# Accumulating the second-layer partial sums in the output by DMA, and splitting every late tile into high and low halves with the high half shared between ScalarE and VectorE

A Trainium2 kernel in raw Bass, reviewed for correctness before it was run.

## The reference

~~~python
import numpy as np
import jax
import jax.numpy as jnp
def _softmax(x, axis=-1):
    return jax.nn.softmax(x, axis=axis)
def _gelu(x):
    return jax.nn.gelu(x, approximate=True)
def _silu(x):
    return jax.nn.silu(x)
def _sigmoid(x):
    return jax.nn.sigmoid(x)
def _layernorm(x, axis=-1, eps=1e-05):
    m = jnp.mean(x, axis=axis, keepdims=True)
    v = jnp.var(x, axis=axis, keepdims=True)
    return (x - m) / jnp.sqrt(v + eps)
def _scatter_add(tgt, idx, src, axis=0):
    return tgt.at[idx].add(src)
def _segment_sum(src, seg, n):
    return jax.ops.segment_sum(src, seg, n)
kernel_name = 'mk_adj_preln_d2_adj_r2_4e5a16'
def setup_inputs(seed: int=0):
    np.random.seed(seed)
    _w = jnp.asarray
    def _rec_inputs():
        import jax
        import jax.numpy as jnp
        _gk = jax.random.key(seed)
        x = -0.000929 + 1 * jax.random.normal(jax.random.fold_in(_gk, 1), (8192, 128), jnp.float32)
        _w = (1.0 + jnp.arange(8192, dtype=jnp.float32)) ** (-0.5)
        _w = _w / _w.mean()
        _pij = jnp.clip(0.000488281 * _w[:, None] * _w[None, :], 0.0, 1.0)
        _a = jax.random.uniform(jax.random.fold_in(_gk, 2), (8192, 8192)) < _pij
        _a = jnp.logical_or(_a, jnp.eye(8192, dtype=bool))
        _af = _a.astype(jnp.float32)
        _af = _af * jax.random.uniform(jax.random.fold_in(_gk, 3), (8192, 8192), jnp.float32, 0.05, 1)
        adj = _af
        return (x, adj)
    x, adj = _rec_inputs()
    def _L0_gnn_setup():
        import jax, jax.numpy as jnp
        import numpy as np
        CUTOFF = 0.5
        key = jax.random.key(seed)
        k_z, k_d, k_w, k_mu, k_sg = jax.random.split(key, 5)
        N, D_IN, D_OUT = (4096, 128, 128)
        z = jax.random.normal(k_z, (N, D_IN), dtype=jnp.float32)
        dist_matrix = jax.random.uniform(k_d, (N, N), dtype=jnp.float32)
        W = jax.random.normal(k_w, (D_IN, D_OUT), dtype=jnp.float32)
        B = jnp.zeros((D_OUT,), dtype=jnp.float32)
        mu = jax.random.normal(k_mu, (1,), dtype=jnp.float32)
        sigma = jax.random.normal(k_sg, (1,), dtype=jnp.float32)
        return {'z': z, 'dist_matrix': dist_matrix, 'W': W, 'B': B, 'mu': mu, 'sigma': sigma}
    _L0_gnn_all = _L0_gnn_setup()
    _L0_gnn_in = {k: v for k, v in _L0_gnn_all.items() if k in ('W', 'B', 'mu', 'sigma')}
    del _L0_gnn_all
    def _L1_gnn_setup():
        import jax, jax.numpy as jnp
        import numpy as np
        N = 4096
        C_IN = 128
        C_OUT = 128
        key = jax.random.key(seed)
        k1, k2, k3, k4 = jax.random.split(key, 4)
        x = jax.random.normal(k1, (N, C_IN), dtype=jnp.float32)
        adj = jax.random.uniform(k2, (N, N), dtype=jnp.float32)
        mask = jax.random.uniform(k3, (N, N), dtype=jnp.float32)
        W = jax.random.normal(k4, (C_OUT, C_IN), dtype=jnp.float32) * (1.0 / np.sqrt(C_IN))
        return {'x': x, 'adj': adj, 'mask': mask, 'W': W}
    _L1_gnn_all = _L1_gnn_setup()
    _L1_gnn_in = {k: v for k, v in _L1_gnn_all.items() if k in ('W',)}
    del _L1_gnn_all
    return {'x': x, 'adj': adj, 'L0_gnn_W': _L0_gnn_in['W'], 'L0_gnn_B': _L0_gnn_in['B'], 'L0_gnn_mu': _L0_gnn_in['mu'], 'L0_gnn_sigma': _L0_gnn_in['sigma'], 'L1_gnn_W': _L1_gnn_in['W']}
def reference(x, adj, L0_gnn_W, L0_gnn_B, L0_gnn_mu, L0_gnn_sigma, L1_gnn_W):
    import jax
    import jax.numpy as jnp
    def _L0_gnn_ref(z, dist_matrix, W, B, mu, sigma):
        import jax, jax.numpy as jnp
        import numpy as np
        CUTOFF = 0.5
        N = dist_matrix.shape[0]
        h = z @ W + B
        mask = (dist_matrix < CUTOFF) & ~jnp.eye(N, dtype=bool)
        r = jnp.where(mask, dist_matrix, 1.0)
        sens = jnp.exp(-(1.0 / r - 1.0 / mu[0]) ** 2 / (2.0 * sigma[0] ** 2))
        S = jnp.where(mask, sens, 0.0)
        return S @ h
    def _L1_gnn_ref(x, adj, mask, W):
        import jax, jax.numpy as jnp
        import numpy as np
        N = 4096
        C_IN = 128
        C_OUT = 128
        n = adj.shape[0]
        adj_eff = adj * mask + jnp.eye(n, dtype=adj.dtype)
        h = jnp.einsum('nc,oc->no', x, W)
        return jnp.matmul(adj_eff, h)
    h = jnp.maximum(_layernorm(x, axis=-1), 0.0)
    x = x + _L0_gnn_ref(h, adj, L0_gnn_W, L0_gnn_B, L0_gnn_mu, L0_gnn_sigma)
    h = jnp.maximum(_layernorm(x, axis=-1), 0.0)
    x = x + _L1_gnn_ref(h, adj, adj, L1_gnn_W)
    return x
_drawn_inputs = setup_inputs
def setup_inputs(seed=0):
    import zlib
    import numpy as np
    out = dict(_drawn_inputs(seed))
    spreads = {'L0_gnn_B': (0.0, 0.8)}
    factors = {'L0_gnn_W': 7.581}
    for name, (base, spread) in spreads.items():
        noise = np.random.default_rng([zlib.crc32(name.encode()), seed]).standard_normal(out[name].shape)
        drawn = base * np.exp(spread * noise) if base else spread * noise
        out[name] = jnp.asarray(drawn.astype(out[name].dtype))
    for name, factor in factors.items():
        out[name] = (out[name] * factor).astype(out[name].dtype)
    return out
~~~

## The kernel before

This version passed the check below.

~~~python
from contextlib import ExitStack
import concourse.bass as bass
from concourse import mybir
ALU = mybir.AluOpType
ACT = mybir.ActivationFunctionType
F32 = mybir.dt.float32
F32R = mybir.dt.float32r
P = 128
D = 128
N = 8192
CHUNK = 512
NC = N // CHUNK
G = CHUNK // P
TILE = G * CHUNK
A_RING = 8
S_RING = 7
XA_RING = 4
LN_EPS = 1e-5
CUTOFF = 0.5
TINY = 2.0 ** -60
QUOTA = [0, 10] + [12] * 13
S_STEPS = NC * NC
H2_STEP = 6
TAIL = 3
OPEN = 4
LAST = S_STEPS - NC
DENSE_RING = 3
DENSE_SLOT = LAST % S_RING
SPLIT_STEP = {10: 3, 11: 3, 13: 5, 12: 7, 14: 12, 15: 16}
SPLIT_AT = {i: [J for J in SPLIT_STEP if SPLIT_STEP[J] == i] for i in SPLIT_STEP.values()}
SPLIT_ORDER = list(SPLIT_STEP)
EVAC = 3
STEAL = 0.5
class Chain:
    def __init__(self, row, sources, final):
        self.row, self.sources, self.final = row, sources, final
class Item:
    def __init__(self, row, source, chain, step):
        self.row, self.source, self.chain, self.step = row, source, chain, step
        self.own = chain is None
def slots_of(c):
    if c == 1:
        n = QUOTA[1]
        first = H2_STEP - 1
        return [first + k * (NC - first) // n for k in range(n)]
    if c < NC - 1:
        n = QUOTA[c]
        return [(2 * k + 1) * NC // (2 * n) for k in range(n)]
    n = NC * NC - 2 * NC + 1 - sum(QUOTA) - TAIL
    return [(2 * k + 1) * NC // (2 * n) for k in range(n)] + [NC + k for k in range(TAIL)]
def next_chain(c, places, done):
    found = None
    late = c == 1 or places[0] >= H2_STEP
    limit = c if late and c < NC - 1 else c - 1
    for row in range(NC):
        if row == c or row == c - 1 and not late:
            continue
        left = [J for J in range(limit) if (row, J) not in done]
        if not left:
            continue
        key = -(STEAL * (row > c) + 1 / len(left)), -row if row < c else row
        if found is None or key > found[0]:
            found = key, row, left
    return found
def make_plan():
    done, chains, items, order = set(), [], [], [list(range(NC))]
    for c in range(1, NC):
        places = slots_of(c)
        own = [J for J in range(c) if (c, J) not in done][-len(places):]
        steps = sorted({i for i in places if i < NC})
        own_at = {steps[(2 * k + 1) * len(steps) // (2 * len(own))]: J for k, J in enumerate(own)}
        own_at.pop(max(own_at))
        own_at[NC - 1 if NC - 1 in steps else steps[-1]] = own[-1]
        if c == NC - 1:
            own_at = {J: J for J in own}
        done.update((c, J) for J in own)
        free, picked, taken = [], [], set()
        for i in places:
            if i in own_at and i not in taken:
                taken.add(i)
                picked.append((i, c, own_at[i], None))
            else:
                free.append(i)
        while free:
            _, row, left = next_chain(c, free, done)
            left = left[:len(free)]
            chain = Chain(row, left, False)
            chains.append(chain)
            done.update((row, J) for J in left)
            picked += [(i, row, J, chain) for i, J in zip(free, left)]
            free = free[len(left):]
        rest = iter(J for J in range(NC) if J not in own)
        order.append([own_at[i] if i in own_at else next(rest) for i in range(NC)])
        picked.sort(key=lambda p: p[0])
        if c == NC - 1:
            for i in steps:
                here = [n for n, p in enumerate(picked) if p[0] == i]
                own_here = [n for n in here if picked[n][3] is None]
                if own_here:
                    picked.insert(here[len(here) // 2], picked.pop(own_here[0]))
        items += [Item(row, J, chain, c * NC + i) for i, row, J, chain in picked]
    ends = [Chain(row, [J for J in range(NC) if (row, J) not in done], True) for row in range(NC)]
    chains += ends
    tail = [(ch, ch.sources[0]) for ch in ends[:OPEN]] + [(ch, ch.sources[1]) for ch in ends[:OPEN]]
    tail += [(ch, J) for ch in ends[OPEN:] for J in ch.sources]
    items += [Item(ch.row, J, ch, S_STEPS + TAIL + k) for k, (ch, J) in enumerate(tail)]
    for k, ch in enumerate(chains):
        ch.index = k
        ch.bank = (k - len(chains) + NC) % OPEN if ch.final else k % 2
    return chains, items, order
CHAINS, ITEMS, ORDER = make_plan()
STEPS = ITEMS[-1].step + 1
AT_STEP = [[] for _ in range(STEPS + 8)]
for m, it in enumerate(ITEMS):
    it.m = m
    AT_STEP[it.step].append(it)
LOADS = []
S_LOAD = [None] * S_STEPS
for s in range(STEPS):
    if s < S_STEPS:
        S_LOAD[s] = len(LOADS)
        LOADS.append((s, None))
    for it in AT_STEP[s]:
        if it.own:
            it.load = S_LOAD[s]
            LOADS[it.load] = (s, it)
        else:
            it.load = len(LOADS)
            LOADS.append((None, it))
SPLITS = [it for it in ITEMS if it.step >= LAST + SPLIT_STEP.get(it.source, STEPS) and it.row != it.source
          and it.m % 5 % 2 == 0]
for it in ITEMS:
    it.split = None
for r, it in enumerate(SPLITS):
    it.split = r
Q_COUNT = {"dve": 0, "act": 0}
for it in ITEMS:
    if it.step >= S_STEPS - NC:
        it.by = "act"
    else:
        it.by = "act" if it.m % (5 if it.step < 4 * NC else 4) == 3 and it.row != it.source else "dve"
    if it.row == it.source:
        it.by = "dve"
    Q_COUNT[it.by] += 1
    it.squares = Q_COUNT[it.by]
def slot_of(t):
    return t % S_RING if t < LAST else DENSE_SLOT + (t - LAST) % DENSE_RING
for it in ITEMS:
    peers = [x for x in ITEMS if x.chain is it.chain and x.row == it.row]
    it.first, it.last = it is peers[0], it is peers[-1]
OWN_LAST = {it.row: it.m for it in ITEMS if it.own and it.last}
for ch in CHAINS:
    mine = [it for it in ITEMS if it.chain is ch]
    ch.begin, ch.end, ch.first_m, ch.last_m = mine[0].step, mine[-1].step, mine[0].m, mine[-1].m
    ch.before = [x for x in CHAINS[:ch.index] if x.row == ch.row]
EVENTS = sorted([(ch.end + 2, 1, ch.row, ch) for ch in CHAINS if not ch.final]
                + [(NC * (c + 1) + 5, 0, c, None) for c in range(NC)], key=lambda e: e[:3])
STORES = {}
for n, (_, _, row, ch) in enumerate(EVENTS):
    STORES.setdefault(row, []).append((n, ch))
def state_before(ch):
    found = None
    for n, other in STORES[ch.row]:
        if other is ch:
            break
        if ch.final or n < [k for k, o in STORES[ch.row] if o is ch][0]:
            found = n
    return found
def prior_of(c):
    mine = [n for n, ch in STORES[c]]
    k = [ch for n, ch in STORES[c]].index(None)
    return mine[k - 1] if k else None
EVENT_INDEX = {(row, None if ch is None else ch.index): n for n, (_, _, row, ch) in enumerate(EVENTS)}
PRIORS = [c for c in range(NC) if prior_of(c) is not None]
EVAC_AFTER, TRANSFERS = {}, []
for ch in CHAINS:
    ch.evac = max(ch.last_m + EVAC, CHAINS[ch.index - 1].evac if ch.index else 0)
    ch.store = ch.evac + 0.5
    EVAC_AFTER.setdefault(min(ch.evac, len(ITEMS)), []).append(ch)
    TRANSFERS.append((ch.store, 0, ch.index))
    if state_before(ch) is not None:
        free = CHAINS[ch.index - XA_RING].store if ch.index >= XA_RING else 0
        free = max([free, ch.first_m - 1] + [o.store for o in ch.before])
        if ch.begin >= (ch.row + 1) * NC:
            free = max(free, [it.m for it in ITEMS if it.step >= (ch.row + 1) * NC + 5][0] + 0.2)
        assert free <= ch.evac, (ch.row, ch.sources, free, ch.evac)
        TRANSFERS.append((free, 1, ch.index))
    ch.after = [o for o in CHAINS[:ch.index] if o.bank == ch.bank]
def first_item(step):
    return [it.m for it in ITEMS if it.step >= step][0]
for c in range(NC):
    TRANSFERS.append((first_item(NC * (c + 1) + 5) + 0.1, 2, c))
    if c in PRIORS:
        TRANSFERS.append((first_item(NC * c + 13), 3, c))
TRANSFERS.sort()
def gnn_program(nc, xT, adjT, W0, B0, mu, sigma, W1T, outT):
    with ExitStack() as ctx:
        def sb(name, shape):
            return ctx.enter_context(nc.sbuf_tensor(name, shape, F32))
        def bank(name):
            return ctx.enter_context(nc.psum_tensor(name, [P, CHUNK], F32))
        def sem(name):
            return ctx.enter_context(nc.semaphore(name))
        acc_dram = nc.dram_tensor("acc_dram", [D, N], F32).ap()
        h1 = sb("h1", [P, NC * G, D])
        h2 = sb("h2", [P, NC * G, D])
        rings = sb("rings", [P, (A_RING + S_RING) * TILE])
        a_ring, s_ring = 0, A_RING
        rings_at = nc.sbuf_base - 4 * (A_RING + S_RING) * TILE
        h1_at = rings_at - 8 * NC * G * D
        def over(name, shape, place):
            return nc.alloc_sbuf_tensor_at(name, shape, F32R, offset=place)
        def slot_at(ring, slot):
            return rings_at + 4 * (ring + slot) * TILE
        low_ring = [over(f"low{n}", [P, TILE], slot_at(a_ring, n)) for n in range(A_RING)]
        high_ring = [over(f"high{n}", [P, TILE], slot_at(s_ring, (DENSE_SLOT + DENSE_RING + n) % S_RING))
                     for n in range(3)]
        h_parts_at = slot_at(s_ring, (DENSE_SLOT + DENSE_RING + 3) % S_RING)
        h2_high, h2_low = {}, {}
        for n, J in enumerate(SPLIT_ORDER):
            place = h_parts_at + 8 * n * G * D if n < 2 else h1_at + 8 * (n - 2) * G * D
            h2_high[J] = over(f"h2_high{J}", [P, G, D], place)
            h2_low[J] = over(f"h2_low{J}", [P, G, D], place + 4 * G * D)
        x_buf = [sb(f"x_buf{n}", [D, CHUNK]) for n in range(2)]
        xa_buf = [sb(f"xa_buf{n}", [D, CHUNK]) for n in range(XA_RING)]
        square_buf = [sb("square_buf", [D, CHUNK]), xa_buf[0]]
        normed_buf = [sb("normed_buf", [D, CHUNK]), xa_buf[1]]
        y_buf = sb("y_buf", [D, CHUNK])
        rstd_columns = sb("rstd_columns", [P, NC * G])
        bias_rows = sb("bias_rows", [P, D])
        w0 = sb("w0", [D, D])
        w1 = sb("w1", [D, D])
        centre_w = sb("centre_w", [D, D])
        mean_of = sb("mean_of", [D, D])
        eye = sb("eye", [P, P])
        small = sb("small", [P, 16])
        mu_c, sigma_c, inv_mu, neg_2c, var2, inv_var2, neg_k, c_sq, exp_bias, tiny_c, eps_c = (
            small[:, n:n + 1] for n in range(11))
        p_l1 = [bank("p_l1a"), bank("p_l1b")]
        p_own = [bank("p_own0"), bank("p_own1")]
        p_x = [bank("p_x0"), bank("p_x1")]
        p_stat = bank("p_stat")
        p_proj = bank("p_proj")
        p_chain = p_x + [p_own[0], p_l1[0]]
        p_node_stat = [p_stat, p_x[0], p_x[1], p_own[1]]
        p_node_proj = [p_proj, p_own[0]]
        a_loaded = [sem(f"a_loaded{n}") for n in range(A_RING)]
        x_loaded = [sem("x_loaded0"), sem("x_loaded1")]
        weights_loaded = sem("weights_loaded")
        params_loaded = sem("params_loaded")
        param_step = sem("param_step")
        eye_zeroed = sem("eye_zeroed")
        eye_ready = sem("eye_ready")
        diag_marked = sem("diag_marked")
        premasked = sem("premasked")
        ln_done = sem("ln_done")
        recip_done = sem("recip_done")
        squared = sem("squared")
        sens_done = sem("sens_done")
        s_used = sem("s_used")
        q_plain = sem("q_plain")
        q_by = {"dve": sem("q_by_dve"), "act": sem("q_by_act")}
        q_used = sem("q_used")
        high_ready = sem("high_ready")
        low_ready = sem("low_ready")
        h_high_done = sem("h_high_done")
        h_split = sem("h_split")
        node_centred = sem("node_centred")
        node_squared = sem("node_squared")
        node_var = sem("node_var")
        node_log = sem("node_log")
        node_rstd = sem("node_rstd")
        node_relu = sem("node_relu")
        node_projected = sem("node_projected")
        h1_ready = sem("h1_ready")
        x1_added = sem("x1_added")
        row_centred = sem("row_centred")
        row_squared = sem("row_squared")
        row_var = sem("row_var")
        row_log = sem("row_log")
        row_rstd = sem("row_rstd")
        row_relu = sem("row_relu")
        row_projected = sem("row_projected")
        h2_ready = sem("h2_ready")
        prior_added = sem("prior_added")
        y_ready = sem("y_ready")
        y_stored = sem("y_stored")
        prior_loaded = sem("prior_loaded")
        xa_loaded = [sem(f"xa_loaded{n}") for n in range(XA_RING)]
        xa_added = sem("xa_added")
        xa_stored = [sem(f"xa_stored{n}") for n in range(XA_RING)]
        def tile(ring, slot):
            return rings[:, (ring + slot) * TILE:(ring + slot + 1) * TILE]
        def block_of(ring, slot, g):
            start = (ring + slot) * TILE + g * CHUNK
            return rings[:, start:start + CHUNK]
        def diagonal(ring, slot):
            start = (ring + slot) * TILE
            v = rings[:, start:start + G * (CHUNK + P)]
            return v.rearrange("p (g n) -> p g n", g=G)[:, :, 0:P]
        def columns(dram, c):
            return dram[:, c * CHUNK:(c + 1) * CHUNK]
        def a_rounds(load):
            return 16 * (load // A_RING + 1)
        block = ctx.enter_context(nc.Block())
        @block.sync
        def _(sp):
            def load_tile(n):
                if n >= A_RING:
                    s, it = LOADS[n - A_RING]
                    if it is not None:
                        sp.wait_ge(q_used, it.m + 1)
                    else:
                        sp.wait_ge(premasked, s + 1)
                s, it = LOADS[n]
                row, J = (s // NC, ORDER[s // NC][s % NC]) if s is not None else (it.row, it.source)
                sp.dma_start(tile(a_ring, n % A_RING), adjT[row * NC + J, :, :]).then_inc(
                    a_loaded[n % A_RING], 16)
            def load_nodes(n):
                if n >= 2:
                    sp.wait_ge(node_centred, n - 1)
                sp.dma_start(x_buf[n % 2][:, :], columns(xT, n)).then_inc(x_loaded[n % 2], 16)
            def load_residual(c):
                if c < 2:
                    sp.wait_ge(node_centred, NC)
                else:
                    sp.wait_ge(row_centred, c - 1)
                if c == 2:
                    sp.wait_ge(y_stored, 16)
                if c > 2:
                    sp.wait_ge(y_ready, c - 2)
                sp.dma_start(x_buf[c % 2][:, :], columns(xT, c)).then_inc(x_loaded[c % 2], 16)
            load_tile(0)
            load_nodes(0)
            load_tile(1)
            load_nodes(1)
            sp.dma_start(mu_c, mu.partition_broadcast(P)).then_inc(params_loaded, 16)
            sp.dma_start(sigma_c, sigma.partition_broadcast(P)).then_inc(params_loaded, 16)
            sp.dma_start(w0[:, :], W0).then_inc(weights_loaded, 16)
            sp.dma_start(w1[:, :], W1T).then_inc(weights_loaded, 16)
            sp.dma_start(bias_rows[:, :], B0.partition_broadcast(P)).then_inc(weights_loaded, 16)
            n = 2
            for s in range(STEPS):
                c, i = divmod(s, NC)
                if s == NC + 1:
                    load_residual(0)
                if i == 9 and 1 <= c < NC:
                    load_residual(c)
                if s < S_STEPS and S_LOAD[s] >= n:
                    load_tile(S_LOAD[s])
                    n = S_LOAD[s] + 1
                for it in AT_STEP[s]:
                    if it.load >= n:
                        load_tile(it.load)
                        n = it.load + 1
                if 2 <= s < NC:
                    load_nodes(s)
        @block.tensor
        def _(pe):
            def l1(t):
                c, i = divmod(t, NC)
                J = ORDER[c][i]
                if c == 0:
                    pe.wait_ge(h1_ready, J + 1)
                if i == 0 and c >= 2:
                    pe.wait_ge(x1_added, c - 1)
                pe.wait_ge(sens_done, t + 1)
                for g in range(G):
                    last = pe.matmul(p_l1[c % 2][:, :], h1[:, J * G + g, :], block_of(s_ring, slot_of(t), g),
                                     start=(i == 0 and g == 0), stop=(i == NC - 1 and g == G - 1))
                last.then_inc(s_used, 1)
            def l2_split(it):
                out = p_own[it.row % 2] if it.own else p_chain[it.chain.bank]
                pe.wait_ge(h_split, SPLIT_ORDER.index(it.source) + 1)
                pe.wait_ge(low_ready, it.split + 1)
                for g in range(G):
                    high = high_ring[it.split % 3][:, g * CHUNK:(g + 1) * CHUNK]
                    low = low_ring[it.load % A_RING][:, g * CHUNK:(g + 1) * CHUNK]
                    h_high, h_low = h2_high[it.source][:, g, :], h2_low[it.source][:, g, :]
                    pe.matmul(out[:, :], h_high, high, start=(it.first and g == 0), stop=False)
                    pe.matmul(out[:, :], h_high, low, start=False, stop=False)
                    last = pe.matmul(out[:, :], h_low, high, start=False, stop=(it.last and g == G - 1))
                last.then_inc(q_used, 1)
            def l2(it):
                if it.first and it.own:
                    if it.row >= 3:
                        pe.wait_ge(y_ready, it.row - 2)
                elif it.first and it.chain.final and it.chain.bank == 2 and it.chain.row < OPEN:
                    pe.wait_ge(y_ready, NC - 2)
                elif it.first and it.chain.final and it.chain.bank == 3 and it.chain.row < OPEN:
                    pe.wait_ge(x1_added, NC - 1)
                elif it.first and it.chain.after:
                    pe.wait_ge(xa_added, it.chain.after[-1].index + 1)
                if it.split is not None:
                    l2_split(it)
                    return
                pe.wait_ge(h2_ready, it.source + 1)
                pe.wait_ge(q_by[it.by], it.squares)
                out = p_own[it.row % 2] if it.own else p_chain[it.chain.bank]
                for g in range(G):
                    last = pe.matmul(out[:, :], h2[:, it.source * G + g, :], block_of(a_ring, it.load % A_RING, g),
                                     start=(it.first and g == 0), stop=(it.last and g == G - 1))
                last.then_inc(q_used, 1)
            def centre_nodes(n):
                pe.wait_ge(x_loaded[n % 2], 16 * (n // 2 + 1))
                if n >= 4:
                    pe.wait_ge(node_rstd, n - 3)
                pe.matmul(p_node_stat[n % 4][:, :], centre_w[:, :], x_buf[n % 2][:, :], start=True,
                          stop=True).then_inc(node_centred, 1)
            def node_variances(n):
                pe.wait_ge(node_squared, n + 1)
                for g in range(G):
                    last = pe.matmul(p_node_stat[n % 4][:, g:g + 1],
                                     square_buf[n % 2][:, g * P:(g + 1) * P], mean_of[:, 0:1],
                                     start=True, stop=True)
                last.then_inc(node_var, 1)
            def project_nodes(n):
                pe.wait_ge(node_relu, n + 1)
                if n == 0:
                    pe.wait_ge(weights_loaded, 48)
                if n >= 2:
                    pe.wait_ge(h1_ready, n - 1)
                for g in range(G):
                    last = pe.matmul(p_node_proj[n % 2][:, g * P:(g + 1) * P],
                                     normed_buf[n % 2][:, g * P:(g + 1) * P], w0[:, :],
                                     start=True, stop=True)
                last.then_inc(node_projected, 1)
            def centre_row(c):
                pe.wait_ge(x1_added, c + 1)
                if c >= 1:
                    pe.wait_ge(row_rstd, c)
                pe.matmul(p_stat[:, :], centre_w[:, :], x_buf[c % 2][:, :], start=True,
                          stop=True).then_inc(row_centred, 1)
            def variance_row(c):
                pe.wait_ge(row_squared, c + 1)
                for g in range(G):
                    last = pe.matmul(p_stat[:, g:g + 1], square_buf[0][:, g * P:(g + 1) * P], mean_of[:, 0:1],
                                     start=True, stop=True)
                last.then_inc(row_var, 1)
            def project_row(c):
                pe.wait_ge(row_relu, c + 1)
                if c >= 1:
                    pe.wait_ge(h2_ready, c)
                for g in range(G):
                    last = pe.matmul(p_proj[:, g * P:(g + 1) * P],
                                     normed_buf[0][:, g * P:(g + 1) * P], w1[:, :],
                                     start=True, stop=True)
                last.then_inc(row_projected, 1)
            pe.wait_ge(param_step, 4)
            centre_nodes(0)
            for s in range(NC):
                if s + 1 < NC:
                    centre_nodes(s + 1)
                if s >= 2:
                    project_nodes(s - 2)
                if s >= 4:
                    l1(s - 4)
                node_variances(s)
            project_nodes(NC - 2)
            l1(NC - 4)
            project_nodes(NC - 1)
            for t in range(NC - 3, NC):
                l1(t)
            for s in range(NC + 3, STEPS + 8):
                c, i = divmod(s, NC)
                if i == 4 and NC - 1 <= c <= NC:
                    centre_row(c - 1)
                if i == 6 and NC - 1 <= c <= NC:
                    project_row(c - 1)
                    variance_row(c - 1)
                if s - 3 < S_STEPS:
                    l1(s - 3)
                if i == 3 and c < NC - 1:
                    centre_row(c - 1)
                if i == 4 and c < NC - 1:
                    project_row(c - 1)
                    variance_row(c - 1)
                if s - 1 < STEPS:
                    for it in AT_STEP[s - 1]:
                        l2(it)
        @block.vector
        def _(dve):
            steps = [0]
            def small_step(instruction):
                steps[0] += 1
                instruction.then_inc(param_step, 1)
                dve.wait_ge(param_step, steps[0])
            dve.memset(eye[:, :], 0.0).then_inc(eye_zeroed, 1)
            small_step(dve.memset(tiny_c, TINY))
            small_step(dve.memset(mean_of[:, :], 1.0 / D))
            small_step(dve.memset(eps_c, LN_EPS))
            dve.wait_ge(eye_ready, 1)
            small_step(dve.tensor_tensor(centre_w[:, :], eye[:, :], mean_of[:, :], ALU.subtract))
            def constants():
                dve.wait_ge(params_loaded, 32)
                small_step(dve.reciprocal(inv_mu, mu_c))
                small_step(dve.tensor_scalar(neg_2c, inv_mu, -2.0, None, ALU.mult))
                small_step(dve.tensor_tensor(var2, sigma_c, sigma_c, ALU.mult))
                small_step(dve.tensor_scalar(var2, var2, 2.0, None, ALU.mult))
                small_step(dve.reciprocal(inv_var2, var2))
                small_step(dve.tensor_scalar(neg_k, inv_var2, -1.0, None, ALU.mult))
                small_step(dve.tensor_tensor(c_sq, inv_mu, inv_mu, ALU.mult))
                small_step(dve.tensor_tensor(exp_bias, c_sq, neg_k, ALU.mult))
            marks = [0]
            def add_eye(ring, slot):
                d = diagonal(ring, slot)
                return dve.tensor_tensor(d, d, eye[:, :].unsqueeze(1).to_broadcast([P, G, P]), ALU.add)
            def premask(t):
                c, i = divmod(t, NC)
                load = S_LOAD[t]
                slot = load % A_RING
                dve.wait_ge(a_loaded[slot], a_rounds(load))
                if ORDER[c][i] == c:
                    add_eye(a_ring, slot).then_inc(diag_marked, 1)
                    marks[0] += 1
                    dve.wait_ge(diag_marked, marks[0])
                if t >= LAST + DENSE_RING:
                    dve.wait_ge(s_used, t - DENSE_RING + 1)
                elif t >= S_RING:
                    dve.wait_ge(s_used, t - S_RING + 1)
                dve.scalar_tensor_tensor(out=tile(s_ring, slot_of(t)), in0=tile(a_ring, slot), scalar=CUTOFF,
                                         in1=tile(a_ring, slot), op0=ALU.is_lt,
                                         op1=ALU.mult).then_inc(premasked, 1)
            def square(t):
                dve.wait_ge(recip_done, t + 1)
                v = tile(s_ring, slot_of(t))
                dve.scalar_tensor_tensor(out=v, in0=v, scalar=neg_2c, in1=v, op0=ALU.add,
                                         op1=ALU.mult).then_inc(squared, 1)
            plain = [0]
            def square_adj(it):
                slot = it.load % A_RING
                dve.wait_ge(a_loaded[slot], a_rounds(it.load))
                if it.own:
                    dve.wait_ge(premasked, LOADS[it.load][0] + 1)
                a = tile(a_ring, slot)
                squares = dve.tensor_tensor(a, a, a, ALU.mult)
                if it.row == it.source:
                    squares.then_inc(q_plain, 1)
                    plain[0] += 1
                    dve.wait_ge(q_plain, plain[0])
                    squares = add_eye(a_ring, slot)
                squares.then_inc(q_by["dve"], 1)
            def halves(it):
                squares = tile(a_ring, it.load % A_RING)
                high = high_ring[it.split % 3]
                dve.wait_ge(q_by[it.by], it.squares)
                if it.split < 3:
                    dve.wait_ge(s_used, LAST)
                else:
                    dve.wait_ge(q_used, SPLITS[it.split - 3].m + 1)
                dve.tensor_copy(high[:, :], squares).then_inc(high_ready, 1)
                dve.wait_ge(high_ready, it.split + 1)
                dve.tensor_tensor(low_ring[it.load % A_RING][:, :], squares, high[:, :].bitcast(F32),
                                  ALU.subtract).then_inc(low_ready, 1)
            def split_h2(J):
                n = SPLIT_ORDER.index(J)
                dve.wait_ge(s_used, LAST if n < 2 else LAST + 2 * (n - 1))
                dve.wait_ge(h2_ready, J + 1)
                rows = slice(J * G, (J + 1) * G)
                dve.tensor_copy(h2_high[J][:, :, :], h2[:, rows, :]).then_inc(h_high_done, 1)
                dve.wait_ge(h_high_done, n + 1)
                dve.tensor_tensor(h2_low[J][:, :, :], h2[:, rows, :], h2_high[J][:, :, :].bitcast(F32),
                                  ALU.subtract).then_inc(h_split, 1)
            def relu_nodes(n):
                dve.wait_ge(node_centred, n + 1)
                if n >= 2:
                    dve.wait_ge(node_projected, n - 1)
                dve.tensor_scalar(normed_buf[n % 2][:, :], p_node_stat[n % 4][:, :], 0.0, None,
                                  ALU.max).then_inc(node_relu, 1)
            def keep_h1(n):
                dve.wait_ge(node_projected, n + 1)
                dve.wait_ge(node_rstd, n + 1)
                if n == 0:
                    dve.wait_ge(weights_loaded, 48)
                for g in range(G):
                    block_n = n * G + g
                    last = dve.scalar_tensor_tensor(
                        out=h1[:, block_n, :], in0=p_node_proj[n % 2][:, g * P:(g + 1) * P],
                        scalar=rstd_columns[:, block_n:block_n + 1], in1=bias_rows[:, :],
                        op0=ALU.mult, op1=ALU.add)
                last.then_inc(h1_ready, 1)
            def add_x1(c):
                dve.wait_ge(s_used, (c + 1) * NC)
                dve.wait_ge(x_loaded[c % 2], 16 * (NC // 2 + c // 2 + 1))
                dve.tensor_tensor(x_buf[c % 2][:, :], p_l1[c % 2][:, :], x_buf[c % 2][:, :],
                                  ALU.add).then_inc(x1_added, 1)
            def relu_row(c):
                dve.wait_ge(row_centred, c + 1)
                if c >= 1:
                    dve.wait_ge(row_projected, c)
                dve.tensor_scalar(normed_buf[0][:, :], p_stat[:, :], 0.0, None,
                                  ALU.max).then_inc(row_relu, 1)
            def keep_h2(c):
                dve.wait_ge(row_projected, c + 1)
                dve.wait_ge(row_rstd, c + 1)
                scale = rstd_columns[:, c * G:(c + 1) * G].unsqueeze(2).to_broadcast([P, G, D])
                dve.tensor_tensor(h2[:, c * G:(c + 1) * G, :],
                                  p_proj[:, :].rearrange("p (g n) -> p g n", g=G), scale,
                                  ALU.mult).then_inc(h2_ready, 1)
            def add_y(c):
                dve.wait_ge(x1_added, c + 1)
                if c in PRIORS:
                    dve.wait_ge(prior_loaded, 16 * (PRIORS.index(c) + 1))
                    dve.tensor_tensor(y_buf[:, :], y_buf[:, :], x_buf[c % 2][:, :],
                                      ALU.add).then_inc(prior_added, 1)
                    dve.wait_ge(prior_added, PRIORS.index(c) + 1)
                elif c >= 2:
                    dve.wait_ge(y_stored, 16 * c)
                dve.wait_ge(q_used, OWN_LAST[c] + 1)
                dve.tensor_tensor(y_buf[:, :], p_own[c % 2][:, :],
                                  (y_buf if c in PRIORS else x_buf[c % 2])[:, :],
                                  ALU.add).then_inc(y_ready, 1)
            def add_chain(ch):
                k = ch.index
                buf = xa_buf[k % XA_RING]
                dve.wait_ge(q_used, ch.last_m + 1)
                if state_before(ch) is None:
                    if k >= XA_RING:
                        dve.wait_ge(xa_stored[k % XA_RING], 16 * (k // XA_RING))
                    dve.tensor_copy(buf[:, :], p_chain[ch.bank][:, :]).then_inc(xa_added, 1)
                else:
                    loads = len([o for o in CHAINS[:k + 1]
                                 if o.index % XA_RING == k % XA_RING and state_before(o) is not None])
                    dve.wait_ge(xa_loaded[k % XA_RING], 16 * loads)
                    dve.tensor_tensor(buf[:, :], p_chain[ch.bank][:, :], buf[:, :], ALU.add).then_inc(xa_added, 1)
            def row_steps(c, i):
                if c > NC:
                    return
                fast = c < NC - 1
                if i == 3:
                    add_x1(c - 1)
                if i == (4 if fast else 5):
                    relu_row(c - 1)
                if i == 5 and c >= 2:
                    add_y(c - 1)
                if i == (6 if fast else 7 if c == NC else 8):
                    keep_h2(c - 1)
            for s in range(STEPS + 8):
                c, i = divmod(s, NC)
                if 2 <= s < S_STEPS + 2:
                    square(s - 2)
                dense = LAST <= s < S_STEPS
                if s < S_STEPS and not dense:
                    premask(s)
                if c >= 1:
                    row_steps(c, i)
                for J in SPLIT_AT.get(s - LAST, []):
                    if s < S_STEPS:
                        split_h2(J)
                for it in AT_STEP[s]:
                    if dense and it is AT_STEP[s][len(AT_STEP[s]) // 2]:
                        premask(s)
                    if it.by == "dve":
                        square_adj(it)
                    if it.m and ITEMS[it.m - 1].split is not None:
                        halves(ITEMS[it.m - 1])
                    if it.step == S_STEPS + TAIL + OPEN + 1:
                        split_h2(NC - 1)
                    for ch in EVAC_AFTER.get(it.m, []):
                        add_chain(ch)
                    if it.m == len(ITEMS) - 1:
                        if it.split is not None:
                            halves(it)
                        for ch in EVAC_AFTER.get(it.m + 1, []):
                            add_chain(ch)
                if 3 <= s < NC + 3:
                    keep_h1(s - 3)
                if s < NC:
                    relu_nodes(s)
                    if s == 1:
                        constants()
        @block.scalar
        def _(act):
            act.preload_act_table_set("natural_log_exp_and_others")
            act.wait_ge(param_step, 3)
            def log(t):
                act.wait_ge(premasked, t + 1)
                v = tile(s_ring, slot_of(t))
                act.activation(v, v, ACT.Ln, bias=tiny_c).then_inc(ln_done, 1)
            def reciprocal(t):
                act.wait_ge(ln_done, t + 1)
                v = tile(s_ring, slot_of(t))
                act.activation(v, v, ACT.Exp, scale=-1.0).then_inc(recip_done, 1)
            def sensitivity(t):
                act.wait_ge(squared, t + 1)
                v = tile(s_ring, slot_of(t))
                act.activation(v, v, ACT.Exp, bias=exp_bias, scale=neg_k).then_inc(sens_done, 1)
            def square_adj(it):
                slot = it.load % A_RING
                act.wait_ge(a_loaded[slot], a_rounds(it.load))
                if it.own:
                    act.wait_ge(premasked, LOADS[it.load][0] + 1)
                a = tile(a_ring, slot)
                act.activation(a, a, ACT.Square).then_inc(q_by["act"], 1)
            def square_nodes(n):
                act.wait_ge(node_relu, n + 1)
                if n >= 2:
                    act.wait_ge(node_var, n - 1)
                act.activation(square_buf[n % 2][:, :], p_node_stat[n % 4][:, :],
                               ACT.Square).then_inc(node_squared, 1)
            def rstd_nodes(n):
                v = rstd_columns[:, n * G:(n + 1) * G]
                act.wait_ge(node_var, n + 1)
                act.activation(v, p_node_stat[n % 4][:, 0:G], ACT.Ln, bias=eps_c).then_inc(node_log, 1)
                act.wait_ge(node_log, n + 1)
                act.activation(v, v, ACT.Exp, scale=-0.5).then_inc(node_rstd, 1)
            def square_row(c):
                act.wait_ge(row_relu, c + 1)
                if c >= 1:
                    act.wait_ge(row_var, c)
                act.activation(square_buf[0][:, :], p_stat[:, :], ACT.Square).then_inc(row_squared, 1)
            def rstd_row(c):
                act.wait_ge(row_var, c + 1)
                if c == 0:
                    act.wait_ge(h1_ready, NC)
                v = rstd_columns[:, c * G:(c + 1) * G]
                act.activation(v, p_stat[:, 0:G], ACT.Ln, bias=eps_c).then_inc(row_log, 1)
                act.wait_ge(row_log, c + 1)
                act.activation(v, v, ACT.Exp, scale=-0.5).then_inc(row_rstd, 1)
            def row_steps(s):
                c, i = divmod(s, NC)
                fast = c < NC - 1
                if i == (4 if fast else 5) and c <= NC:
                    square_row(c - 1)
                if i == (5 if fast else 7) and c <= NC:
                    rstd_row(c - 1)
            for s in range(STEPS + 8):
                c, i = divmod(s, NC)
                if 1 <= s < S_STEPS + 1:
                    reciprocal(s - 1)
                if s == 2:
                    act.wait_ge(param_step, 12)
                dense = LAST <= s < S_STEPS
                if 2 <= s < S_STEPS + 2:
                    sensitivity(s - 2)
                if s < S_STEPS and not dense:
                    log(s)
                if c >= 1:
                    row_steps(s)
                for it in AT_STEP[s]:
                    if it.by == "act":
                        square_adj(it)
                if dense:
                    log(s)
                if s < NC:
                    square_nodes(s)
                if 1 <= s < NC + 1:
                    rstd_nodes(s - 1)
            for k in range(XA_RING):
                act.wait_ge(xa_stored[k], 16 * len(CHAINS[k::XA_RING]))
        @block.gpsimd
        def _(pool):
            pool.wait_ge(eye_zeroed, 1)
            pool.affine_select(out=eye[:, :], in_=eye[:, :], compare_op=ALU.not_equal, fill=1.0, base=0,
                               pattern=[[-1, P]], channel_multiplier=1).then_inc(eye_ready, 1)
            def store_y(c):
                if c == 0:
                    pool.wait_ge(x1_added, 1)
                else:
                    pool.wait_ge(y_ready, c)
                pool.dma_start(columns(acc_dram, c), (x_buf[0] if c == 0 else y_buf)[:, :]).then_inc(
                    y_stored, 16)
            def wait_state(n):
                _, _, row, ch = EVENTS[n]
                if ch is None:
                    pool.wait_ge(y_stored, 16 * (row + 1))
                else:
                    pool.wait_ge(xa_stored[ch.index % XA_RING], 16 * (ch.index // XA_RING + 1))
            def load_prior(c):
                if c > 1:
                    pool.wait_ge(y_stored, 16 * c)
                wait_state(prior_of(c))
                pool.dma_start(y_buf[:, :], columns(acc_dram, c)).then_inc(prior_loaded, 16)
            def load_state(ch):
                if state_before(ch) is None:
                    return
                k = ch.index
                if k >= XA_RING:
                    pool.wait_ge(xa_stored[k % XA_RING], 16 * (k // XA_RING))
                wait_state(state_before(ch))
                pool.dma_start(xa_buf[k % XA_RING][:, :], columns(acc_dram, ch.row)).then_inc(
                    xa_loaded[k % XA_RING], 16)
            def store_chain(ch):
                pool.wait_ge(xa_added, ch.index + 1)
                pool.dma_start(columns(outT if ch.final else acc_dram, ch.row),
                             xa_buf[ch.index % XA_RING][:, :]).then_inc(xa_stored[ch.index % XA_RING], 16)
            for _, kind, n in TRANSFERS:
                if kind == 0:
                    store_chain(CHAINS[n])
                elif kind == 1:
                    load_state(CHAINS[n])
                elif kind == 2:
                    store_y(n)
                else:
                    load_prior(n)
def kernel(x, adj, L0_gnn_W, L0_gnn_B, L0_gnn_mu, L0_gnn_sigma, L1_gnn_W):
    import numpy as np
    import concourse.bacc as bacc
    from concourse.bass_utils import run_bass_kernel_spmd
    tiles = np.asarray(adj).reshape(NC, CHUNK, NC, G, P).transpose(0, 2, 4, 3, 1)
    arrays = {
        "xT": np.ascontiguousarray(np.asarray(x).T),
        "adjT": np.ascontiguousarray(tiles).reshape(NC * NC, P, TILE),
        "W0": np.ascontiguousarray(L0_gnn_W),
        "B0": np.ascontiguousarray(L0_gnn_B),
        "mu": np.ascontiguousarray(L0_gnn_mu),
        "sigma": np.ascontiguousarray(L0_gnn_sigma),
        "W1T": np.ascontiguousarray(np.asarray(L1_gnn_W).T),
    }
    nc = bacc.Bacc("TRN2", target_bir_lowering=False, num_devices=1)
    args = [nc.dram_tensor(name, a.shape, mybir.dt.from_np(a.dtype), kind="ExternalInput").ap()
            for name, a in arrays.items()]
    outT = nc.dram_tensor("outT", (D, N), F32, kind="ExternalOutput").ap()
    gnn_program(nc, *args, outT)
    r = run_bass_kernel_spmd(nc, [arrays], core_ids=[0])
    return np.ascontiguousarray(r.results[0]["outT"].T)
~~~

## The change

The running sum of each output row no longer makes a round trip through `acc_dram`. Every partial result (the row's own part, each chain, each final chain) goes straight to `outT` through a GpSimd DMA, the first as a plain write and the later ones with `accum_op` add, each waiting for the row's previous one. This removes the state loads, the prior loads and the VectorE add of each prior in `add_y`. The freed VectorE time pays for splitting all late off-diagonal tiles into float32r halves, and two of every five high halves move to ScalarE as a Copy.

~~~diff
--- before.py
+++ after.py
@@ -126,14 +126,15 @@
             LOADS[it.load] = (s, it)
         else:
             it.load = len(LOADS)
             LOADS.append((None, it))
-SPLITS = [it for it in ITEMS if it.step >= LAST + SPLIT_STEP.get(it.source, STEPS) and it.row != it.source
-          and it.m % 5 % 2 == 0]
+SPLITS = [it for it in ITEMS if it.step >= LAST + SPLIT_STEP.get(it.source, STEPS) and it.row != it.source]
 for it in ITEMS:
     it.split = None
 for r, it in enumerate(SPLITS):
     it.split = r
+    it.high_by = "act" if r % 5 in (1, 3) else "dve"
+    it.highs = len([x for x in SPLITS[:r + 1] if x.high_by == it.high_by])
 Q_COUNT = {"dve": 0, "act": 0}
 for it in ITEMS:
     if it.step >= S_STEPS - NC:
         it.by = "act"
@@ -152,47 +153,25 @@
 for ch in CHAINS:
     mine = [it for it in ITEMS if it.chain is ch]
     ch.begin, ch.end, ch.first_m, ch.last_m = mine[0].step, mine[-1].step, mine[0].m, mine[-1].m
     ch.before = [x for x in CHAINS[:ch.index] if x.row == ch.row]
-EVENTS = sorted([(ch.end + 2, 1, ch.row, ch) for ch in CHAINS if not ch.final]
+EVENTS = sorted([(ch.end + 2 + (S_STEPS if ch.final else 0), 1, ch.row, ch) for ch in CHAINS]
                 + [(NC * (c + 1) + 5, 0, c, None) for c in range(NC)], key=lambda e: e[:3])
-STORES = {}
-for n, (_, _, row, ch) in enumerate(EVENTS):
-    STORES.setdefault(row, []).append((n, ch))
-def state_before(ch):
-    found = None
-    for n, other in STORES[ch.row]:
-        if other is ch:
-            break
-        if ch.final or n < [k for k, o in STORES[ch.row] if o is ch][0]:
-            found = n
-    return found
-def prior_of(c):
-    mine = [n for n, ch in STORES[c]]
-    k = [ch for n, ch in STORES[c]].index(None)
-    return mine[k - 1] if k else None
-EVENT_INDEX = {(row, None if ch is None else ch.index): n for n, (_, _, row, ch) in enumerate(EVENTS)}
-PRIORS = [c for c in range(NC) if prior_of(c) is not None]
+BEFORE, LATEST = {}, {}
+for _, _, row, ch in EVENTS:
+    BEFORE[(row, ch)] = LATEST.get(row)
+    LATEST[row] = (row, ch)
 EVAC_AFTER, TRANSFERS = {}, []
 for ch in CHAINS:
     ch.evac = max(ch.last_m + EVAC, CHAINS[ch.index - 1].evac if ch.index else 0)
     ch.store = ch.evac + 0.5
     EVAC_AFTER.setdefault(min(ch.evac, len(ITEMS)), []).append(ch)
     TRANSFERS.append((ch.store, 0, ch.index))
-    if state_before(ch) is not None:
-        free = CHAINS[ch.index - XA_RING].store if ch.index >= XA_RING else 0
-        free = max([free, ch.first_m - 1] + [o.store for o in ch.before])
-        if ch.begin >= (ch.row + 1) * NC:
-            free = max(free, [it.m for it in ITEMS if it.step >= (ch.row + 1) * NC + 5][0] + 0.2)
-        assert free <= ch.evac, (ch.row, ch.sources, free, ch.evac)
-        TRANSFERS.append((free, 1, ch.index))
     ch.after = [o for o in CHAINS[:ch.index] if o.bank == ch.bank]
 def first_item(step):
     return [it.m for it in ITEMS if it.step >= step][0]
 for c in range(NC):
     TRANSFERS.append((first_item(NC * (c + 1) + 5) + 0.1, 2, c))
-    if c in PRIORS:
-        TRANSFERS.append((first_item(NC * c + 13), 3, c))
 TRANSFERS.sort()
 def gnn_program(nc, xT, adjT, W0, B0, mu, sigma, W1T, outT):
     with ExitStack() as ctx:
         def sb(name, shape):
@@ -200,9 +179,8 @@
         def bank(name):
             return ctx.enter_context(nc.psum_tensor(name, [P, CHUNK], F32))
         def sem(name):
             return ctx.enter_context(nc.semaphore(name))
-        acc_dram = nc.dram_tensor("acc_dram", [D, N], F32).ap()
         h1 = sb("h1", [P, NC * G, D])
         h2 = sb("h2", [P, NC * G, D])
         rings = sb("rings", [P, (A_RING + S_RING) * TILE])
         a_ring, s_ring = 0, A_RING
@@ -260,9 +238,9 @@
         s_used = sem("s_used")
         q_plain = sem("q_plain")
         q_by = {"dve": sem("q_by_dve"), "act": sem("q_by_act")}
         q_used = sem("q_used")
-        high_ready = sem("high_ready")
+        high_by = {"dve": sem("high_by_dve"), "act": sem("high_by_act")}
         low_ready = sem("low_ready")
         h_high_done = sem("h_high_done")
         h_split = sem("h_split")
         node_centred = sem("node_centred")
@@ -281,13 +259,10 @@
         row_rstd = sem("row_rstd")
         row_relu = sem("row_relu")
         row_projected = sem("row_projected")
         h2_ready = sem("h2_ready")
-        prior_added = sem("prior_added")
         y_ready = sem("y_ready")
         y_stored = sem("y_stored")
-        prior_loaded = sem("prior_loaded")
-        xa_loaded = [sem(f"xa_loaded{n}") for n in range(XA_RING)]
         xa_added = sem("xa_added")
         xa_stored = [sem(f"xa_stored{n}") for n in range(XA_RING)]
         def tile(ring, slot):
             return rings[:, (ring + slot) * TILE:(ring + slot + 1) * TILE]
@@ -543,14 +518,15 @@
             def halves(it):
                 squares = tile(a_ring, it.load % A_RING)
                 high = high_ring[it.split % 3]
                 dve.wait_ge(q_by[it.by], it.squares)
-                if it.split < 3:
-                    dve.wait_ge(s_used, LAST)
-                else:
-                    dve.wait_ge(q_used, SPLITS[it.split - 3].m + 1)
-                dve.tensor_copy(high[:, :], squares).then_inc(high_ready, 1)
-                dve.wait_ge(high_ready, it.split + 1)
+                if it.high_by == "dve":
+                    if it.split < 3:
+                        dve.wait_ge(s_used, LAST)
+                    else:
+                        dve.wait_ge(q_used, SPLITS[it.split - 3].m + 1)
+                    dve.tensor_copy(high[:, :], squares).then_inc(high_by["dve"], 1)
+                dve.wait_ge(high_by[it.high_by], it.highs)
                 dve.tensor_tensor(low_ring[it.load % A_RING][:, :], squares, high[:, :].bitcast(F32),
                                   ALU.subtract).then_inc(low_ready, 1)
             def split_h2(J):
                 n = SPLIT_ORDER.index(J)
@@ -598,32 +574,20 @@
                                   p_proj[:, :].rearrange("p (g n) -> p g n", g=G), scale,
                                   ALU.mult).then_inc(h2_ready, 1)
             def add_y(c):
                 dve.wait_ge(x1_added, c + 1)
-                if c in PRIORS:
-                    dve.wait_ge(prior_loaded, 16 * (PRIORS.index(c) + 1))
-                    dve.tensor_tensor(y_buf[:, :], y_buf[:, :], x_buf[c % 2][:, :],
-                                      ALU.add).then_inc(prior_added, 1)
-                    dve.wait_ge(prior_added, PRIORS.index(c) + 1)
-                elif c >= 2:
+                if c >= 2:
                     dve.wait_ge(y_stored, 16 * c)
                 dve.wait_ge(q_used, OWN_LAST[c] + 1)
-                dve.tensor_tensor(y_buf[:, :], p_own[c % 2][:, :],
-                                  (y_buf if c in PRIORS else x_buf[c % 2])[:, :],
+                dve.tensor_tensor(y_buf[:, :], p_own[c % 2][:, :], x_buf[c % 2][:, :],
                                   ALU.add).then_inc(y_ready, 1)
             def add_chain(ch):
                 k = ch.index
                 buf = xa_buf[k % XA_RING]
                 dve.wait_ge(q_used, ch.last_m + 1)
-                if state_before(ch) is None:
-                    if k >= XA_RING:
-                        dve.wait_ge(xa_stored[k % XA_RING], 16 * (k // XA_RING))
-                    dve.tensor_copy(buf[:, :], p_chain[ch.bank][:, :]).then_inc(xa_added, 1)
-                else:
-                    loads = len([o for o in CHAINS[:k + 1]
-                                 if o.index % XA_RING == k % XA_RING and state_before(o) is not None])
-                    dve.wait_ge(xa_loaded[k % XA_RING], 16 * loads)
-                    dve.tensor_tensor(buf[:, :], p_chain[ch.bank][:, :], buf[:, :], ALU.add).then_inc(xa_added, 1)
+                if k >= XA_RING:
+                    dve.wait_ge(xa_stored[k % XA_RING], 16 * (k // XA_RING))
+                dve.tensor_copy(buf[:, :], p_chain[ch.bank][:, :]).then_inc(xa_added, 1)
             def row_steps(c, i):
                 if c > NC:
                     return
                 fast = c < NC - 1
@@ -691,8 +655,15 @@
                 if it.own:
                     act.wait_ge(premasked, LOADS[it.load][0] + 1)
                 a = tile(a_ring, slot)
                 act.activation(a, a, ACT.Square).then_inc(q_by["act"], 1)
+                if it.split is not None and it.high_by == "act":
+                    act.wait_ge(q_by["act"], it.squares)
+                    if it.split < 3:
+                        act.wait_ge(s_used, LAST)
+                    else:
+                        act.wait_ge(q_used, SPLITS[it.split - 3].m + 1)
+                    act.activation(high_ring[it.split % 3][:, :], a, ACT.Copy).then_inc(high_by["act"], 1)
             def square_nodes(n):
                 act.wait_ge(node_relu, n + 1)
                 if n >= 2:
                     act.wait_ge(node_var, n - 1)
@@ -752,48 +723,35 @@
         def _(pool):
             pool.wait_ge(eye_zeroed, 1)
             pool.affine_select(out=eye[:, :], in_=eye[:, :], compare_op=ALU.not_equal, fill=1.0, base=0,
                                pattern=[[-1, P]], channel_multiplier=1).then_inc(eye_ready, 1)
+            def wait_before(row, ch):
+                if BEFORE[(row, ch)] is None:
+                    return ALU.bypass
+                _, other = BEFORE[(row, ch)]
+                if other is None:
+                    pool.wait_ge(y_stored, 16 * (row + 1))
+                else:
+                    pool.wait_ge(xa_stored[other.index % XA_RING], 16 * (other.index // XA_RING + 1))
+                return ALU.add
             def store_y(c):
                 if c == 0:
                     pool.wait_ge(x1_added, 1)
                 else:
                     pool.wait_ge(y_ready, c)
-                pool.dma_start(columns(acc_dram, c), (x_buf[0] if c == 0 else y_buf)[:, :]).then_inc(
-                    y_stored, 16)
-            def wait_state(n):
-                _, _, row, ch = EVENTS[n]
-                if ch is None:
-                    pool.wait_ge(y_stored, 16 * (row + 1))
-                else:
-                    pool.wait_ge(xa_stored[ch.index % XA_RING], 16 * (ch.index // XA_RING + 1))
-            def load_prior(c):
-                if c > 1:
-                    pool.wait_ge(y_stored, 16 * c)
-                wait_state(prior_of(c))
-                pool.dma_start(y_buf[:, :], columns(acc_dram, c)).then_inc(prior_loaded, 16)
-            def load_state(ch):
-                if state_before(ch) is None:
-                    return
-                k = ch.index
-                if k >= XA_RING:
-                    pool.wait_ge(xa_stored[k % XA_RING], 16 * (k // XA_RING))
-                wait_state(state_before(ch))
-                pool.dma_start(xa_buf[k % XA_RING][:, :], columns(acc_dram, ch.row)).then_inc(
-                    xa_loaded[k % XA_RING], 16)
+                how = wait_before(c, None)
+                pool.dma_start(columns(outT, c), (x_buf[0] if c == 0 else y_buf)[:, :],
+                               accum_op=how).then_inc(y_stored, 16)
             def store_chain(ch):
                 pool.wait_ge(xa_added, ch.index + 1)
-                pool.dma_start(columns(outT if ch.final else acc_dram, ch.row),
-                             xa_buf[ch.index % XA_RING][:, :]).then_inc(xa_stored[ch.index % XA_RING], 16)
+                how = wait_before(ch.row, ch)
+                pool.dma_start(columns(outT, ch.row), xa_buf[ch.index % XA_RING][:, :],
+                               accum_op=how).then_inc(xa_stored[ch.index % XA_RING], 16)
             for _, kind, n in TRANSFERS:
                 if kind == 0:
                     store_chain(CHAINS[n])
-                elif kind == 1:
-                    load_state(CHAINS[n])
-                elif kind == 2:
+                else:
                     store_y(n)
-                else:
-                    load_prior(n)
 def kernel(x, adj, L0_gnn_W, L0_gnn_B, L0_gnn_mu, L0_gnn_sigma, L1_gnn_W):
     import numpy as np
     import concourse.bacc as bacc
     from concourse.bass_utils import run_bass_kernel_spmd
~~~

## The check

The check is the build for the chip, then a run in the instruction-level simulator with its race detector on. The run must end, and the outputs must be finite and agree with the reference within bounds. The ways it can end:

A. it passes
B. a data race: two accesses to the same memory (SBUF, PSUM or DRAM) that nothing orders, a PSUM bank conflict among them
C. a semaphore race: a wait that different increments can meet, or an increment or clear that is not ordered with a wait and can change what the wait sees
D. deadlock or hang: instructions wait on each other for ever, whether the build finds the cycle, the simulator stops, or the run times out
E. NaN or inf turns up in an output or on the way
F. wrong values: finite, but they differ from the reference by more than the check allows
G. a read of memory that was never written or still holds another tile's data, or an access out of bounds
H. the build refuses the kernel: no space, an operand or instruction that the hardware rules do not allow, or a check of the builder such as low-precision accumulation
I. the chip stops the program with an error

## The review, before the run

**Order of writes to one row of `outT`.** The first event of a row uses `ALU.bypass`. Each later one waits for the event before it in `EVENTS`, then adds. Pool issues in `TRANSFERS` order, so the two orders must agree per row, or Pool waits on its own later DMA.
- A row's y event is at step Y = 16(row+1)+5.
- A chain on row c-1 in stage c needs `places[0] >= H2_STEP`, so it starts at 16c+6, after Y = 16c+5. Its store, at `last_m + 3.5` or later, follows y at `first_item(Y) + 0.1`.
- The exception is c = 1, row 0: the item is m = 0 at step 21 = Y. The event is 23 against 21 and the transfer 3.5 against 0.1, so they agree.
- A chain on a row above c ends at least a whole stage before that row's Y, a dozen or more items earlier.
- Final chains get `+ S_STEPS` and the highest indices. `evac` never decreases, and y(15) goes at 227.1 while the first final store is at 232.5.

Every row has a bypass first, so no add reads unwritten DRAM. Different rows use disjoint columns. The DMA skill page allows accumulation only from GpSimd and demands a wait on the earlier DMA's semaphore; both hold.

**`y_buf` and `y_stored`.** `add_y(c)` now always does `dve.wait_ge(y_stored, 16 * c)` for c >= 2. `store_y(c)` needs `y_ready` c, so only stores 0..c-1 can have counted. `store_y(1)` at 10.1 follows `store_chain(0)` at 3.5, and that one waits for `y_stored` 16. Two y stores are never in flight together.

**`xa_buf`.** `add_chain` waits for 16·(k//4) on its slot's `xa_stored`, exactly the earlier stores of that slot. Slots 0 and 1 alias `square_buf[1]` and `normed_buf[1]`. VectorE passed `keep_h1(15)`, which waits for `node_projected` and `node_rstd`, before chain 0. Every y store is covered by the final chain of its row, and the last ScalarE waits cover those.

**`high_ring`.** Splits start at step 243. The high slots are s_ring slots 5, 6 and 0, while dense tiles use 2, 3 and 4. Splits r < 3 wait for `s_used` 240. Later ones wait for `q_used` of split r-3, and TensorE reached that only after `low_ready`, so VectorE's read has also ended. `low` overwrites the squares only after `dve.wait_ge(high_by[it.high_by], it.highs)`, so ScalarE's Copy has read them. Counts are per engine and match `highs`. All split items have `by = "act"`, since diagonals are excluded, so each act-high split reaches the new Copy.

**Deadlock, the place that deserves least trust.** ScalarE now blocks inside `square_adj` on TensorE's progress, with `log(s)` still ahead of it.
- Dense steps hold 3 or 4 items, so split r-3 can lie in the same step s. TensorE reaches it in loop s+1 after `l1(s-2)`, whose sensitivity ScalarE finished at the top of loop s.
- VectorE does `halves(m-3)` at item m-2, which needs nothing later from ScalarE. `premask(s)` needs `s_used` s-2, from `l1(s-3)` in TensorE's loop s.
- A chain's first item f can wait for an evacuation at item f+1 at the latest. VectorE needs only `halves(f)` to get there, which waits for items up to f-3.
- Tail: item 229 needs `split_h2(15)` at step 264. VectorE reaches it after `halves(229)`. ScalarE first depends on 229 at item 233. Row 4 starts at 233 and waits for row 0, evacuated at 232.
- Row 14 and 15 steps on ScalarE come before that step's items.

**Loads.** A tile load waits for the one eight loads back. In the dense part that is about two steps earlier, already behind TensorE.

**Numerics and rules.** The three products drop only low·low. The share of split tiles rises from about three fifths to all, with no new kind of error. The ScalarE Copy writes a float32r tile, as VectorE's did; the ScalarE page says copy sits in every table set. The rounding of that write and the `accum_op` keyword are the remaining unknowns. A DMA row is 512 fp32, under the 2048-element limit.

Chances: A 0.85, B 0.03, C 0.01, D 0.03, E 0.01, F 0.03, G 0.01, H 0.03, I 0.00.
Forecast: A

## The result

The version passed the check. It also gave the right result on a Trainium2 chip.

## Why

No run with a wait left out is shown, so what follows is traced from the code. The pass itself is shown by the simulator and by the chip.

**Order of the adds into `outT`.** `BEFORE` links each write of a row to the one before it. `wait_before` waits for that write's semaphore and returns `ALU.add`, or returns `ALU.bypass` where there is none. The Trainium skill, on the page "DMA: Bandwidth & Descriptors", says an accumulate reads its destination and writes it later with nothing held in between, so the earlier semaphore must be awaited. Each add does that.
- Row 15 shows why the bypass must follow the event order. Stage 1 already stores a chain for it with source 0, long before `store_y(15)`. A plain write in `store_y` would have erased that chain.
- Row 0 is the tight case. Its chain 0 is item 0 at step 21, the same step as its y event. Its event is at 23 against 21 and its transfer at 3.5 against 0.1, so Pool issues the y store first. In the opposite order Pool would have waited for a store standing later in its own stream.

**Counts on `y_stored`.** For c >= 2, `dve.wait_ge(y_stored, 16 * c)` comes before the write to `y_buf`. `add_y(1)` has no such wait. There Pool's own order serves: `store_chain(0)` waits for `y_stored` 16 before Pool reaches `store_y(1)`.

**Two writers of the high halves.** The old single `high_ready` with `it.split + 1` assumed one writer. ScalarE's Copy for split 1 waits only for its own squares and for `s_used` 240, so it could have raised a shared count before VectorE's split 0 was copied. `high_by` is one semaphore per engine, and `it.highs` counts that engine's splits only. VectorE reads the high half and overwrites the squares only after `dve.wait_ge(high_by[it.high_by], it.highs)`, which also covers ScalarE's read of the squares.

**Reuse of the three high slots.** The first three splits wait for `s_used` 240, and later ones for `q_used` of split r-3. TensorE raises that count after its matmuls, and those waited for `low_ready`, so VectorE's read has ended too. The slots are 5, 6 and 0, while dense tiles use 2, 3 and 4.

**The new ScalarE wait.** In ScalarE's loop s the order is `sensitivity(s - 2)`, the items with the new `q_used` wait, then `log(s)`. TensorE raises the count for an item of step s in its loop s+1, after `l1(s - 2)`. That needs `sensitivity(s - 2)`, which stands before the blocked item. VectorE supplies the low half of item m at item m+1, and its `premask(s)` waits for `l1(s - 3)` and for a tile load that depends on step s - 2 or earlier. So nothing that releases the wait stands behind it. Waiting for a split only one or two back would have reached closer to work not yet done; that variant was not run.

**Numerics.** The dropped product is low times low, as before. Each partial result is still summed in fp32 PSUM and then written or added to its row of the fp32 `outT`.

**Not settled.** The runs show values within the check's bounds. They do not show how exactly ScalarE's Copy rounds into the float32r tile. No times are printed.

## On a chip

A simulator pass leaves open whether accumulating DMAs and cross-engine reuse keep their order under real timing; the skill page on DMA says an accumulate's read and its later write are not held together on the chip. Here a Trainium2 run also gave the right result, and the code's `wait_before` supplies the semaphore wait that page asks for.

## The review in hindsight

The forecast was right. The step that decided it was the check that each row's event order in `EVENTS` and its Pool order in `TRANSFERS` agree, with row 0 worked out as "23 against 21" and "3.5 against 0.1". The deadlock trace of the new ScalarE wait was the second: it placed `log(s)` behind the blocked item and showed that the sensitivity TensorE needs is issued before it.

One number is wrong: "`store_y(1)` at 10.1". Its key is `first_item(37) + 0.1`. Stage 1 holds items 0 to 9, and stage 2 puts items 10 to 13 at steps 32, 34, 35 and 36, so item 14 at step 38 is the first and the key is 14.1. The conclusion, that it follows `store_chain(0)` at 3.5, does not change.

## What to carry to other kernels

When partial sums move from a load-add-store round trip to accumulating DMAs, list every write to each destination in issue order. Check that the first is a plain write, that each later one waits for the full semaphore of the one before, and that the issuing queue never waits for a transfer standing later in its own stream. When a job is shared between two engines, give each its own semaphore and its own count. Then check that an engine's new wait can be released without any work standing behind it in that engine's stream.
